# A change to a kernel

A Trainium2 kernel in raw Bass. Each change is traced through the code before it is run; then its result is given, and at the end why.

## The inputs

The reference program's inputs, by name, type and shape:

~~~text
x: float32 [128, 128, 256]
adj: float32 [128, 128, 128]
L0_gnn_W1: float32 [512, 256]
L0_gnn_b1: float32 [512]
L0_gnn_gamma: float32 [512]
L0_gnn_beta: float32 [512]
L0_gnn_W2: float32 [256, 512]
L0_gnn_b2: float32 [256]
L1_gnn_W: float32 [256, 256]
L1_gnn_a: float32 [512, 1]
L2_gnn_Wv: float32 [256, 256]
L2_gnn_bv: float32 [256]
L2_gnn_aw: float32 [512, 1]
L2_gnn_ab: float32 [1]
L2_gnn_Wk: float32 [3, 256, 256]
L2_gnn_bk: float32 [3, 256]
L3_gnn_W_qk: float32 [128, 256]
L3_gnn_W_v: float32 [256, 256]
~~~

## The kernel

This version passes the check below. Parts that the changes do not touch are left out, as marked.

~~~python
from contextlib import ExitStack
# ... lines 2 to 7 stand in the diff
EPS_LN = 1e-5
EPS_SUM = 1e-12
SLOPE = 0.2
NEG_INF = -9.0e15
TINY = 1.2e-38
P = 128
class Round:
    def __init__(self, i, groups, G, steady=False):
        self.i, self.G, self.total, self.steady = i, G, groups * G, steady
        def has(n):
            return steady or 0 <= n < groups
        self.has_next, self.has_front, self.has_mid = has(i + 1), has(i), has(i - 1)
        self.has_late, self.has_tail = has(i - 2), has(i - 3)
    def _value(self, n, k):
        v = n * self.G + k
        if self.steady:
            return v
        return None if v <= 0 else min(v, self.total)
    def next(self, k):
        return self._value(self.i + 1, k)
    def front(self, k):
        return self._value(self.i, k)
    def mid(self, k):
        return self._value(self.i - 1, k)
    def late(self, k):
        return self._value(self.i - 2, k)
    def tail(self, k):
        return self._value(self.i - 3, k)
    def loads(self, n):
        return (n + 1) * 16
def wait(eng, sem, value):
    if value is not None:
        eng.wait_ge(sem, value)
def gnn_stack(nc, x, adjT, w1T, w2T, cols, rows, l1_w, l2_wv, l2_wk, wvT, wqkT, out):
    N, C, D = x.shape
    DH = w1T.shape[1]
    KC = D // P
    HC = DH // P
    G = 4
    GROUPS = N // G
    PAIRS = G // 2
    FIRST_STEADY = 4
    ATT = wqkT.shape[1] // 2
    assert C == P and G * C == 512 and GROUPS > FIRST_STEADY + 1
    K2, K1, K0, KALL = 0, D + 2, 2 * D + 2, 3 * D + 2
    R = {}
    at = 0
    for name, n in (("b2", D), ("a1", D), ("a2", D), ("aw1", D), ("aw2", D), ("bv", D), ("bk0", D), ("bk1", D),
                    ("bk2", D), ("ab", 1)):
        R[name] = (at, n)
        at += n
    ROWS = at
# ... lines 60 to 88 stand in the diff
        adj_l = sb("adj_l", G, C)
        inc_T = sb("inc_T", G, C)
# ... lines 91 to 99 left out
        res0 = sb("res0", G, D)
        deg = sb("deg", 4, G)
# ... lines 102 to 129 stand in the diff
        zb = sb("zb", G, C)
        alT = sb("alT", G, C)
        p1 = sb("p1", G, D)
        p0 = sb("p0", G, D)
# ... lines 134 to 141 stand in the diff
        wex = sb("wex", C)
        wsm = sb("wsm", 4)
# ... lines 144 to 167 stand in the diff
            for i in range(GROUPS - 1, GROUPS + 3):
                body(Round(i, GROUPS, G))
        block = ctx.enter_context(nc.Block())
        def group(t, n):
            if isinstance(n, int):
                return t[n * G:(n + 1) * G].rearrange("g p d -> p g d")
# ... lines 174 to 191 stand in the diff
                    if r.steady or r.i >= 0:
                        wait(sp, S["pen_ready"], r.front(G))
                        wait(sp, S["binc_ready"], r.front(G))
                        sp.dma_start(adj_f[:], group(adjT, r.i + 1)).then_inc(S["adj_f_loaded"], 16)
                        wait(sp, S["h0_ready"], r.front(G))
                        wait(sp, S["xb_ready"], r.front(G))
                        sp.dma_start(x_in[:], group(x, r.i + 1)).then_inc(S["x_loaded"], 16)
                if r.has_tail:
                    wait(sp, S["x4_ready"], r.tail(G))
                    sp.dma_start(group(out, r.i - 3), x4[:]).then_inc(S["stored"], 16)
                if r.has_mid:
                    wait(sp, S["al_ready"], r.mid(G))
                    wait(sp, S["ak_ready"], r.late(G))
                    sp.dma_start(adj_l[:], adj_m[:]).then_inc(S["adj_l_loaded"], 16)
                    sp.wait_ge(S["adj_l_loaded"], r.loads(r.i - 1))
                if r.has_front:
                    sp.dma_start(adj_m[:], group(adjT, r.i)).then_inc(S["adj_m_loaded"], 16)
# ... lines 209 to 211 left out
        def _(pe):
            def product(dst, lhsT, rhs, chunks):
# ... lines 214 to 240 stand in the diff
                    wait(pe, S["vb_ready"], r.mid(2 * (g // 2) + 2))
                    product(ps[:, g // 2, (g % 2) * (C + 1):(g % 2 + 1) * (C + 1)],
# ... lines 243 to 245 left out
            def next_d(r):
                pe.wait_ge(S["s_copied"], r.next(2))
                pe.wait_ge(S["deg_ready"], r.next(G))
                for g in range(G):
                    last = spread(ps[:, 0, g * C:(g + 1) * C], deg[:, 3, g:g + 1])
                last.then_inc(S["rd_spread"], G)
            def next_y(r):
                for c in range(KC):
# ... lines 254 to 258 left out
                    for g in range(G):
                        pe.wait_ge(S["gt_ready"], r.next(G))
                        pe.wait_ge(S["h0_ready"], r.next(g + 1))
                        last = product(ps[:, 1 + c, g * C:(g + 1) * C], lambda k: h0[:, g, c * P:(c + 1) * P],
                                       lambda k: gt[:, g, :], 1)
                    last.then_inc(S["yT_ready"], 2)
            U_BANKS = (5, 6, 7, 1)
            def front_w1(r, hc):
# ... lines 267 to 279 stand in the diff
                        for s_, v_ in free[g // 2]:
                            wait(pe, s_, v_)
                    for c in range(KC):
                        last = pe.transpose(ps[:, banks[g // 2], ((g % 2) * KC + c) * P:((g % 2) * KC + c + 1) * P],
                                            h[:, g, c * P:(c + 1) * P], ident[:])
# ... lines 285 to 300 stand in the diff
                pe.wait_ge(S["sij_ready"], r.mid(G))
                wait(pe, S["hst_ready"], r.front(G))
                for g in range(G):
                    last = spread(ps[:, 0, g * C:(g + 1) * C], sij[:, g, 1:2])
                last.then_inc(S["b2_spread"], G)
            Z_BANKS = (3, 5)
            def front_w2(r, b):
                for g in (2 * b, 2 * b + 1):
# ... lines 309 to 313 left out
                    product(ps[:, Z_BANKS[b], (g % 2) * D:(g % 2 + 1) * D], lambda c: hT[:, c, g * C:(g + 1) * C],
                            lambda c: w2_sb[:, c, :], HC).then_inc(S["zr_ready"], 1)
# ... lines 316 to 328 stand in the diff
                    pe.wait_ge(S["p2_copied"], r.mid(g + 1))
                    wait(pe, *free[g])
                    product(ps[:, g, 0:D + 1], lambda c: alT[:, g, :], lambda c: p2[:, g, :],
                            1).then_inc(S["ap_ready"], 1)
            VQK_BANKS = (6, 7, 3, 2)
            def late_vqk(r, g):
# ... lines 335 to 342 stand in the diff
                    product(ps[:, 4 + g // 2, (g % 2) * D:(g % 2 + 1) * D], lambda c: gt[:, g, :],
                            lambda c: z[:, g, :], 1).then_inc(S["c2_ready"], 1)
            def mid_az(r):
                for g in range(G):
                    pe.wait_ge(S["z1_ready"], r.mid(g + 1 if g > 1 else 2))
                    product(ps[:, g // 2, (g % 2) * D:(g % 2 + 1) * D], lambda c: alT[:, g, :],
                            lambda c: p1[:, g, :], 1).then_inc(S["az_ready"], 1)
# ... lines 350 to 365 stand in the diff
                for g in range(G):
                    last = spread(ps[:, 2, g * C:(g + 1) * C], wh12[:, g, 0:1])
# ... lines 368 to 389 left out
            def body(r):
                for hc in range(HC):
                    if r.has_front:
                        front_w1(r, hc)
# ... lines 394 to 400 stand in the diff
                if r.has_mid:
# ... lines 402 to 421 left out
                if r.has_mid:
# ... lines 423 to 429 stand in the diff
                    mid_p0(r, 1)
                if r.has_front:
# ... lines 432 to 446 left out
                if r.has_front:
# ... lines 448 to 455 stand in the diff
                return act.activation(dst, src, ACT.Copy, scale=scale)
            def copy_vqk(r, g, b):
# ... lines 458 to 466 stand in the diff
                    scaled(p0[:, g, :], ps[:, 2 + b, (g % 2) * D:(g % 2 + 1) * D],
                           rs[:, 2, g:g + 1]).then_inc(S["p0_copied"], 1)
            def body(r):
                for hc, b in enumerate((5, 6, 7, 1)):
                    if r.has_front:
                        act.wait_ge(S["u_ready"], r.front(hc + 1))
                        act.activation(hT[:, hc, :], ps[:, b, :], ACT.Relu,
                                       bias=cols_sb[:, 0, hc:hc + 1]).then_inc(S["hT_ready"], 1)
                    if hc == 0 and r.has_tail:
                        act.wait_ge(S["wmax_ready"], r.tail(G))
                        act.activation(wex[0:G, :], ps[0:G, 3, 256:256 + C], ACT.Exp, bias=wsm[0:G, 0:1],
                                       accum_out=wsm[0:G, 1:2]).then_inc(S["wex_ready"], G)
# ... lines 479 to 485 stand in the diff
                        scaled(p2[:, g, 0:D], ps[:, 4 + g, 0:D], rs[:, 2, g:g + 1]).then_inc(S["p2_copied"], 1)
                    for g in range(G):
# ... lines 488 to 507 stand in the diff
                    act.wait_ge(S["nmr_ready"], r.next(G))
                    wait(act, S["res0_ready"], r.front(G))
# ... lines 510 to 512 left out
                if r.has_mid:
                    copy_p0(r, 0)
# ... lines 515 to 521 stand in the diff
                if r.has_next:
                    for b in range(PAIRS):
# ... lines 524 to 529 left out
                    copy_vqk(r, 3, 2)
# ... lines 531 to 537 stand in the diff
                if r.has_front:
                    act.wait_ge(S["rz_ready"], r.front(G))
# ... lines 540 to 543 left out
                if r.has_front:
                    for b in range(PAIRS):
# ... lines 546 to 552 stand in the diff
                pool.wait_ge(ready, value)
# ... lines 554 to 560 stand in the diff
                pool.affine_select(ident[:], ident[:], [[-1, P]], ALU.not_equal, 1.0, base=0,
                                   channel_multiplier=1).then_inc(S["consts_made"], 1)
                pool.memset(mean_w[:], 1.0 / DH).then_inc(S["consts_made"], 1)
# ... lines 564 to 569 stand in the diff
                    for hc in range(HC):
                        pool.wait_ge(S["hT_ready"], r.front(hc + 1))
                        pool.tensor_tensor(sq[:, hc, :], hT[:, hc, :], hT[:, hc, :], ALU.mult).then_inc(S["sq_step"], 1)
# ... lines 573 to 576 left out
                    pool.tensor_tensor(sq[:, 0:2, :], sq[:, 0:2, :], sq[:, 2:4, :], ALU.add).then_inc(S["sq_half"], G)
                    pool.wait_ge(S["sq_half"], r.front(G))
                    pool.tensor_tensor(sq[:, 0, :], sq[:, 0, :], sq[:, 1, :], ALU.add).then_inc(S["sq_done"], G)
# ... lines 580 to 586 left out
                    pool.tensor_tensor(alT[:], zb[:], adj_m[:], ALU.mult).then_inc(S["al_ready"], G)
# ... lines 588 to 602 left out
                if r.has_mid:
                    for b in range(PAIRS):
                        s = slice(2 * b, 2 * b + 2)
                        pool.wait_ge(S["p0_copied"], r.mid(2 * b + 2))
                        pool.tensor_tensor(p0[:, s, :], p0[:, s, :], bk[:].rearrange("p (a d) -> p a d", a=1)
# ... lines 608 to 661 stand in the diff
                        dve.wait_ge(st, value(g))
# ... lines 663 to 676 left out
            def centred(layer, src, dst, value, st, ag, done, before=None):
                def tail(g):
                    dve.wait_ge(ag, value(g + 1))
                    dve.tensor_scalar(dst[:, g, :], src[:, g, :], mv[:, layer, g, 0:1], 0.0, ALU.subtract,
                                      ALU.max).then_inc(done, 1)
                moments(layer, src, value, st, ag, before, tail)
# ... lines 683 to 733 left out
                dve.tensor_scalar(sjc[:], sij[:, :, 0], c0[:, 3:4], None, ALU.add).then_inc(S["sjc_ready"], G)
            def mid_logits(r):
                dve.wait_ge(S["zb_ready"], r.mid(G))
                dve.scalar_tensor_tensor(zb[:], zb[:], SLOPE, zb[:], ALU.mult, ALU.max).then_inc(S["lb_ready"], G)
# ... lines 738 to 749 left out
                dve.tensor_tensor(hs[:], hT[:, 0:2, :], hT[:, 2:4, :], ALU.add).then_inc(S["hs_half"], G)
                dve.wait_ge(S["hs_half"], r.front(G))
                dve.tensor_tensor(hs[:, 0, :], hs[:, 0, :], hs[:, 1, :], ALU.add).then_inc(S["hs_done"], G)
# ... lines 753 to 757 left out
                dve.tensor_tensor(hmean[:, 0, :], hst[:, :, 0], hst[:, :, 0], ALU.mult).then_inc(S["hm_a"], G)
                dve.wait_ge(S["hm_a"], r.front(G))
                dve.tensor_tensor(hmean[:, 1, :], hst[:, :, 1], hmean[:, 0, :], ALU.subtract).then_inc(S["hm_b"], G)
                dve.wait_ge(S["hm_b"], r.front(G))
                dve.tensor_scalar(hmean[:, 2, :], hmean[:, 1, :], 0.0, None, ALU.max).then_inc(S["hvar_ready"], G)
# ... lines 763 to 768 left out
            def front_ln1(r):
                def residual(g):
                    if g % 2 == 0:
                        dve.wait_ge(S["res0_ready"], r.front(g + 2))
                        dve.wait_ge(S["c2_ready"], r.front(g + 2))
# ... lines 774 to 780 stand in the diff
                    dve.wait_ge(S["az_ready"], r.mid(2 * (g // 2) + 2))
# ... lines 782 to 788 left out
            def front_logits(r):
                dve.wait_ge(S["b1_spread"], r.front(G))
                for g in range(G):
# ... lines 792 to 801 stand in the diff
                dve.tensor_tensor(wh12[:], ps[:, 4:8, D:D + 2], rs[:, 1, :].rearrange("p (g a) -> p g a", a=1)
                                  .broadcast_to((P, G, 2)), ALU.mult).then_inc(S["wh12_ready"], G)
# ... lines 804 to 808 left out
                dve.tensor_tensor(rz[:, 1, :], rz[:, 0, :], rs[:, 1, :], ALU.mult).then_inc(S["rz_ready"], G)
# ... lines 810 to 814 left out
                dve.tensor_reduce(wrow[:], qak[:], AX_X, ALU.add).then_inc(S["w_ready"], G)
            def tail_max(r):
                dve.wait_ge(S["wT_ready"], r.tail(G))
                dve.tensor_reduce(wsm[0:G, 0:1], ps[0:G, 3, 256:256 + C], AX_X, ALU.max,
                                  negate=True).then_inc(S["wmax_ready"], G)
# ... lines 820 to 824 left out
            def tail_out(r):
# ... lines 826 to 828 left out
                if r.steady or r.i > 3:
                    dve.wait_ge(S["stored"], r.loads(r.i - 4))
# ... lines 831 to 836 stand in the diff
                if r.has_mid:
                    mid_elu(r)
# ... lines 839 to 857 stand in the diff
                    next_prepare(r)
                if r.has_front:
                    front_z(r, 1)
# ... lines 861 to 869 stand in the diff
                    front_columns(r)
# ... lines 871 to 882 left out
                if r.has_mid:
# ... lines 884 to 891 stand in the diff
    from concourse import mybir as _mybir
# ... lines 893 to 920 left out
~~~

## The check

Each version is built for the chip and then run in the instruction-level simulator with its race detector on. The run must end, and the outputs must be finite and agree with the reference within bounds. A version can fail by a data race, a semaphore race, a deadlock, NaN or inf, wrong values, a read of memory that it has not written, or a refusal by the build. The simulator fills memory that was never written with NaN and refuses most reads of bytes that still belong to an earlier tile.

## Change 1, to the kernel above

~~~diff
--- before.py
+++ after.py
@@ -2,6 +2,7 @@
 import concourse.bass as bass
 from concourse import mybir
 F32 = mybir.dt.float32
+F32R = mybir.dt.float32r
 ALU = mybir.AluOpType
 ACT = mybir.ActivationFunctionType
 AX_X = mybir.AxisListType.X
@@ -60,29 +61,26 @@
     with ExitStack() as ctx:
         def sb(name, *shape):
             return ctx.enter_context(nc.sbuf_tensor(name, [P, *shape], F32))
+        def split(name, *shape):
+            return [ctx.enter_context(nc.sbuf_tensor(f"{name}_{part}", [P, *shape], F32R)) for part in ("hi", "lo")]
         def sem(name):
             return ctx.enter_context(nc.semaphore(name))
         ps = ctx.enter_context(nc.psum_tensor("ps", [P, 8, 512], F32))
         ident = sb("ident", P)
         ones = sb("ones", P)
         mean_w = sb("mean_w", P)
+        c0 = sb("c0", 5)
         neg_half = sb("neg_half", G)
-        w1_sb = sb("w1_sb", KC, DH)
-        w2_raw = sb("w2_raw", HC, D)
+        w1s = split("w1", KC, DH)
         w2_sb = sb("w2_sb", HC, D)
-        beta_rep = sb("beta_rep", HC, P)
         cols_sb = sb("cols_sb", 3, HC)
-        rows_sb = ctx.enter_context(nc.sbuf_tensor("rows_sb", [1, ROWS], F32))
         b2m1 = sb("b2m1", D)
         bw = sb("bw", D)
-        vec = sb("vec", 5, D)
         bk = sb("bk", D)
-        c0 = sb("c0", 4)
-        scrap = sb("scrap", D)
-        wl1 = sb("wl1", KC, D + 2)
-        wv_raw = sb("wv_raw", KC, D)
-        wl2 = sb("wl2", KC, KALL)
-        wl3 = sb("wl3", KC, D + 2 * ATT)
+        att_cols = sb("att_cols", KC, 4)
+        wl1s = split("wl1", KC, D + 2)
+        wl2s = split("wl2", KC, KALL)
+        wl3s = split("wl3", KC, D + 2 * ATT)
         x_in = sb("x_in", G, D)
         adj_f = sb("adj_f", G, C)
         adj_m = sb("adj_m", G, C)
@@ -102,28 +100,26 @@
         s_sb = sb("s_sb", G, C)
         gt = sb("gt", G, C)
         nmr = sb("nmr", 2, G)
-        yT = sb("yT", KC, G * C)
+        yTs = split("yT", KC, G * C)
         hT = sb("hT", HC, G * C)
-        sq = sb("sq", HC, G * C)
-        hs = sb("hs", 2, G * C)
+        hsq = sb("hsq", HC + 2, G * C)
+        sq, hs = hsq[:, 0:HC, :], hsq[:, HC:HC + 2, :]
         hst = sb("hst", G, 2)
         hmean = sb("hmean", 3, G)
         z = sb("z", G, D)
         x1 = sb("x1", G, D)
-        h1 = sb("h1", G, D)
-        h1T = sb("h1T", G, KC, C)
+        h = sb("h", G, D)
+        h1Ts = split("h1T", G, KC, C)
         wh12 = sb("wh12", G, 2)
         q = sb("q", G, C)
         qmax = sb("qmax", 3, G)
-        lr = sb("lr", G, C)
         pT = sb("pT", G, C)
         zsum = sb("zsum", G)
         rz = sb("rz", 2, G)
         wh = sb("wh", G, D)
         el = sb("el", G, D)
         x2 = sb("x2", G, D)
-        h2 = sb("h2", G, D)
-        h2T = sb("h2T", G, KC, C)
+        h2Ts = split("h2T", G, KC, C)
         p2 = sb("p2", G, D + 1)
         sij = sb("sij", G, 2)
         sjc = sb("sjc", G)
@@ -134,8 +130,7 @@
         rsum = sb("rsum", 2, G)
         x3n = sb("x3n", G, D)
         x3 = sb("x3", G, D)
-        h3 = sb("h3", G, D)
-        h3T = sb("h3T", G, KC, C)
+        h3Ts = split("h3T", G, KC, C)
         vqk = sb("vqk", G, D + 2 * ATT)
         qak = sb("qak", G, ATT)
         wrow = sb("wrow", G)
@@ -144,24 +139,42 @@
         wn = sb("wn", G)
         wcol = sb("wcol", G)
         x4 = sb("x4", G, D)
+        def stage(buffer, dims, *sizes):
+            flat = buffer[:].rearrange("p a b -> p (a b)")
+            n = 1
+            for v in sizes:
+                n *= v
+            return flat[:, 0:n].rearrange(f"p ({dims}) -> p {dims}", **dict(zip(dims.split()[:-1], sizes)))
+        raw_rows = hsq[:].rearrange("p a b -> p (a b)")[:, 0:ROWS]
+        raw_w1 = stage(x2, "c n", KC, DH)
+        raw_w2 = stage(x4, "c n", HC, D)
+        raw_l1 = stage(p1, "c n", KC, D)
+        raw_wv = stage(h, "c n", KC, D)
+        raw_wk = stage(hT, "k c n", 3, KC, D)
+        raw_l3 = stage(x3n, "c n", KC, D + 2 * ATT)
+        beta_rep = stage(zb, "c n", HC, P)
+        scrap = stage(el, "n", D)
         names = """
-        x_loaded adj_f_loaded adj_m_loaded adj_l_loaded stored weights_loaded rows_loaded
-        consts_made zeros_made pool_zero rows_spread rows_used w2_scaled beta_spread w2_mean w2_ready set_dve set_step
+        x_loaded adj_f_loaded adj_m_loaded adj_l_loaded stored weights_loaded rows_loaded b2_loaded
+        consts_made zeros_made pool_zero rows_used w2_scaled beta_spread w2_mean w2_ready set_dve set_pool weights_hi weights_lo folded q_scaled
         counted clamped inv_b binc_ready pen_ready x_read
         st0 ag0 h0_ready var0 rs0_ready xb_ready
         s_ready s_copied deg_a deg_b deg_ready rd_spread gt_ready nm0 nmr_ready filled res0_ready
-        yT_ready yT_copied u_ready hT_ready sq_step sq_half sq_done hs_half hs_done hsums_ready zr_ready hst_ready hm_a hm_b hm_c hvar_ready vare_h rsh_ready z_ready
+        yT_ready yT_copied yT_lo u_ready hT_ready sq_step sq_half sq_done hs_half hs_done hsums_ready zr_ready hst_ready hm_a hm_b hm_c hvar_ready vare_h rsh_ready z_ready
         c2_ready x1_ready st1 ag1 h1_ready var1 rs1_ready
-        h1T_ready h1T_copied wh_ready wh12_ready b1_spread q_ready qm_a qm_b qm_c lz lr_ready pT_ready rz_a rz_ready whs_ready
+        h1T_ready h1T_copied h1T_lo wh_ready wh12_ready b1_spread q_ready qm_a qm_b qm_c lz lr_ready pT_ready rz_a rz_ready whs_ready
         att_ready el_ready ea_ready x2_ready
-        st2 ag2 h2_ready var2 rs2_ready h2T_ready h2T_copied p2_ready p2_copied sij_ready sjc_ready b2_spread zb_ready lb_ready eb_ready al_ready
+        st2 ag2 h2_ready var2 rs2_ready h2T_ready h2T_copied h2T_lo p2_ready p2_copied sij_ready sjc_ready b2_spread zb_ready lb_ready eb_ready al_ready
         p1_ready p1_copied ap_ready rsum_a rsum_ready z1_ready p0_ready p0_copied p0b_ready az_ready vb_ready x3_ready x3_moved
-        st3 ag3 h3_ready var3 rs3_ready h3T_ready h3T_copied vqk_ready vqk_copied ak_ready qak_ready w_ready
+        st3 ag3 h3_ready var3 rs3_ready h3T_ready h3T_copied h3T_lo vqk_ready vqk_copied ak_ready qak_ready w_ready
         wT_ready wmax_ready wex_ready wz_ready wn_ready wback_ready wcol_ready x4_ready
         """.split()
         S = {n: sem(n) for n in names}
-        def rounds(eng, body):
-            for i in range(-1, FIRST_STEADY):
+        def rounds(eng, body, setup=None):
+            body(Round(-1, GROUPS, G))
+            if setup:
+                setup()
+            for i in range(FIRST_STEADY):
                 body(Round(i, GROUPS, G))
             with eng.Fori(FIRST_STEADY, GROUPS - 1) as i:
                 body(Round(i, GROUPS, G, steady=True))
@@ -174,18 +187,20 @@
             return t[bass.ds(n * G, G)].rearrange("g p d -> p g d")
         @block.sync
         def _(sp):
+            def chunked(w):
+                return w.rearrange("(c p) n -> p c n", p=P)
+            def spread_row(name):
+                a, n = R[name]
+                return rows[:, a:a + n].broadcast_to((P, n))
             sp.dma_start(adj_f[:], group(adjT, 0)).then_inc(S["adj_f_loaded"], 16)
             sp.dma_start(x_in[:], group(x, 0)).then_inc(S["x_loaded"], 16)
-            sp.dma_start(rows_sb[:], rows).then_inc(S["rows_loaded"], 16)
-            for dst, src in ((cols_sb[:], cols), (w2_raw[:], w2T.rearrange("(c p) n -> p c n", p=P)),
-                             (w1_sb[:], w1T.rearrange("(c p) n -> p c n", p=P)),
-                             (wl1[:, :, 0:D], l1_w.rearrange("(c p) n -> p c n", p=P)),
-                             (wv_raw[:], l2_wv.rearrange("(c p) n -> p c n", p=P)),
-                             (wl2[:, :, K2:K2 + D], l2_wk[2].rearrange("(c p) n -> p c n", p=P)),
-                             (wl2[:, :, K1:K1 + D], l2_wk[1].rearrange("(c p) n -> p c n", p=P)),
-                             (wl2[:, :, K0:K0 + D], l2_wk[0].rearrange("(c p) n -> p c n", p=P)),
-                             (wl3[:, :, 0:D], wvT.rearrange("(c p) n -> p c n", p=P)),
-                             (wl3[:, :, D:], wqkT.rearrange("(c p) n -> p c n", p=P))):
+            sp.dma_start(b2m1[:], spread_row("b2")).then_inc(S["b2_loaded"], 16)
+            for dst, src in ((raw_w1, chunked(w1T)), (raw_l1, chunked(l1_w)), (raw_w2, chunked(w2T)), (cols_sb[:], cols)):
+                sp.dma_start(dst, src).then_inc(S["weights_loaded"], 16)
+            sp.dma_start(raw_rows, rows.broadcast_to((P, ROWS))).then_inc(S["rows_loaded"], 16)
+            for dst, src in ((raw_wk[:, 0], chunked(l2_wk[2])), (raw_wk[:, 1], chunked(l2_wk[1])),
+                             (raw_wk[:, 2], chunked(l2_wk[0])), (raw_wv, chunked(l2_wv)),
+                             (raw_l3[:, :, 0:D], chunked(wvT)), (raw_l3[:, :, D:], chunked(wqkT))):
                 sp.dma_start(dst, src).then_inc(S["weights_loaded"], 16)
             def body(r):
                 if r.has_next:
@@ -214,27 +229,22 @@
                 for c in range(chunks):
                     last = pe.matmul(dst, lhsT(c), rhs(c), start=(c == 0), stop=(c == chunks - 1))
                 return last
+            def split_product(dst, lhsT, rhs, chunks, late, lo_ready):
+                order = ((0, 0), (0, 1), (1, 0)) if late == 0 else ((0, 0), (1, 0), (0, 1))
+                passes = [(a, b, c) for a, b in order for c in range(chunks)]
+                for k, (a, b, c) in enumerate(passes):
+                    if k == 2 * chunks:
+                        wait(pe, *lo_ready)
+                    last = pe.matmul(dst, lhsT(a, c), rhs(b, c), start=(k == 0), stop=(k == len(passes) - 1))
+                return last
             def setup():
-                pe.wait_ge(S["consts_made"], 4)
-                pe.wait_ge(S["rows_loaded"], 16)
-                for k, name in enumerate(("b2", "a1", "a2", "aw1", "aw2", "bv")):
-                    a, n = R[name]
-                    pe.matmul(ps[:, k, 0:n], ones[0:1, :], rows_sb[:, a:a + n],
-                              start=True, stop=True).then_inc(S["rows_spread"], 1)
-                for k in range(3):
-                    a, n = R[f"bk{k}"]
-                    last = pe.matmul(ps[:, 6, 0:n], ones[0:1, :], rows_sb[:, a:a + n], start=(k == 0), stop=(k == 2))
-                last.then_inc(S["rows_spread"], 1)
-                a, n = R["ab"]
-                pe.matmul(ps[:, 7, 0:n], ones[0:1, :], rows_sb[:, a:a + n],
-                          start=True, stop=True).then_inc(S["rows_spread"], 1)
-                pe.wait_ge(S["rows_used"], 8)
                 pe.wait_ge(S["beta_spread"], HC)
-                product(ps[:, 0, 0:D], lambda c: beta_rep[:, c, :], lambda c: w2_raw[:, c, :],
+                pe.wait_ge(S["w2_scaled"], HC)
+                product(ps[:, 3, 0:D], lambda c: beta_rep[:, c, :], lambda c: raw_w2[:, c, :],
                         HC).then_inc(S["w2_mean"], 1)
-                product(ps[:, 1, 0:D], lambda c: mean_w[:], lambda c: w2_sb[:, c, 0:D], HC).then_inc(S["w2_mean"], 1)
-                pe.wait_ge(S["w2_ready"], 1)
+                product(ps[:, 4, 0:D], lambda c: mean_w[:], lambda c: w2_sb[:, c, 0:D], HC).then_inc(S["w2_mean"], 1)
                 pe.wait_ge(S["set_dve"], 1)
+                pe.wait_ge(S["set_pool"], 1)
             def next_s(r):
                 for g in range(G):
                     pe.wait_ge(S["binc_ready"], r.next(g + 1))
@@ -267,13 +277,14 @@
                 pe.wait_ge(S["yT_copied"], r.front(G))
                 if hc < 3:
                     wait(pe, S["whs_ready"], r.mid(hc + 2))
-                product(ps[:, U_BANKS[hc], :], lambda c: w1_sb[:, c, hc * P:(hc + 1) * P],
-                        lambda c: yT[:, c, :], KC).then_inc(S["u_ready"], 1)
+                split_product(ps[:, U_BANKS[hc], :], lambda a, c: w1s[a][:, c, hc * P:(hc + 1) * P],
+                              lambda b, c: yTs[b][:, c, :], KC,
+                              1, (S["yT_lo"], r.front(G))).then_inc(S["u_ready"], 1)
             def late_h3(r, b):
-                transposes(h3, S["h3_ready"], r.late, (1, 2), S["h3T_ready"],
+                transposes(S["h3_ready"], r.late, (1, 2), S["h3T_ready"],
                            (((S["p1_copied"], r.mid(2)), (S["hT_ready"], r.front(G))), ((S["p1_copied"], r.mid(G)),)),
                            (2 * b, 2 * b + 1))
-            def transposes(h, h_ready, value, banks, ready, free, graphs=range(G)):
+            def transposes(h_ready, value, banks, ready, free, graphs=range(G)):
                 for g in graphs:
                     pe.wait_ge(h_ready, value(g + 1))
                     if g % 2 == 0:
@@ -285,16 +296,20 @@
                     last.then_inc(ready, 1)
             def mid_p2(r):
                 for g in range(G):
-                    pe.wait_ge(S["h2T_copied"], r.mid(2 * (g // 2) + 2 if g else G))
+                    pe.wait_ge(S["h2T_copied"], r.mid(2 * (g // 2) + 2))
+                    if g == 0:
+                        pe.wait_ge(S["h2T_lo"], r.mid(G))
                     if g:
                         wait(pe, S["hT_ready"], r.front(g))
-                    product(ps[:, 4 + g, 0:D + 2], lambda c: h2T[:, g, c, :],
-                            lambda c: wl2[:, c, K2:K2 + D + 2], KC).then_inc(S["p2_ready"], 1)
+                    split_product(ps[:, 4 + g, 0:D + 2], lambda a, c: h2Ts[a][:, g, c, :],
+                                  lambda b, c: wl2s[b][:, c, K2:K2 + D + 2], KC,
+                                  0, (S["h2T_lo"], r.mid(2 * (g // 2) + 2))).then_inc(S["p2_ready"], 1)
             def mid_p1(r):
                 for g in range(G):
                     wait(pe, S["hT_ready"], r.front(G))
-                    product(ps[:, 1 + g // 2, (g % 2) * D:(g % 2 + 1) * D], lambda c: h2T[:, g, c, :],
-                            lambda c: wl2[:, c, K1:K1 + D], KC).then_inc(S["p1_ready"], 1)
+                    split_product(ps[:, 1 + g // 2, (g % 2) * D:(g % 2 + 1) * D], lambda a, c: h2Ts[a][:, g, c, :],
+                                  lambda b, c: wl2s[b][:, c, K1:K1 + D], KC,
+                                  0, (S["h2T_lo"], r.mid(G))).then_inc(S["p1_ready"], 1)
                     if r.has_front:
                         front_sums(r, g)
             def mid_b2(r):
@@ -316,13 +331,13 @@
             def front_sums(r, g):
                 pe.wait_ge(S["hs_done"], r.front(G))
                 pe.wait_ge(S["sq_done"], r.front(G))
-                wait(pe, S["h2T_copied"], r.mid(2))
+                wait(pe, S["h2T_lo"], r.mid(2))
                 for k, t in enumerate((hs, sq)):
                     last = product(ps[:, 0, 2 * g + k:2 * g + k + 1], lambda c: t[:, 0, g * C:(g + 1) * C],
                                    lambda c: ones[:, 0:1], 1)
                 last.then_inc(S["hsums_ready"], 1)
             def mid_ap(r):
-                free = ((S["zb_ready"], r.mid(G)), (S["h3T_copied"], r.late(2)), (S["h3T_copied"], r.late(G)),
+                free = ((S["zb_ready"], r.mid(G)), (S["h3T_lo"], r.late(2)), (S["h3T_lo"], r.late(G)),
                         (S["z_ready"], r.front(2)))
                 for g in range(G):
                     pe.wait_ge(S["al_ready"], r.mid(G))
@@ -335,8 +350,9 @@
                 pe.wait_ge(S["h3T_copied"], r.late(2 * (g // 2) + 2))
                 wait(pe, *((S["p2_copied"], r.mid(3)), (S["p2_copied"], r.mid(G)), (S["p0_copied"], r.mid(G)),
                            (S["q_ready"], r.front(G)))[g])
-                product(ps[:, VQK_BANKS[g], 0:D + 2 * ATT], lambda c: h3T[:, g, c, :], lambda c: wl3[:, c, :],
-                        KC).then_inc(S["vqk_ready"], 1)
+                split_product(ps[:, VQK_BANKS[g], 0:D + 2 * ATT], lambda a, c: h3Ts[a][:, g, c, :],
+                              lambda b, c: wl3s[b][:, c, :], KC,
+                              0, (S["h3T_lo"], r.late(2 * (g // 2) + 2))).then_inc(S["vqk_ready"], 1)
             def front_c2(r):
                 for g in range(G):
                     pe.wait_ge(S["z_ready"], r.front(2 * (g // 2) + 2))
@@ -350,16 +366,18 @@
             def mid_p0(r, b):
                 for g in (2 * b, 2 * b + 1):
                     pe.wait_ge(S["z1_ready"], r.mid(G))
-                    product(ps[:, 2 + g // 2, (g % 2) * D:(g % 2 + 1) * D], lambda c: h2T[:, g, c, :],
-                            lambda c: wl2[:, c, K0:K0 + D], KC).then_inc(S["p0_ready"], 1)
+                    split_product(ps[:, 2 + g // 2, (g % 2) * D:(g % 2 + 1) * D], lambda a, c: h2Ts[a][:, g, c, :],
+                                  lambda b, c: wl2s[b][:, c, K0:K0 + D], KC,
+                                  0, (S["h2T_lo"], r.mid(G))).then_inc(S["p0_ready"], 1)
             def front_wh(r):
-                free = ((S["x1_ready"], r.front(2)), (S["x1_ready"], r.front(G)), (S["h1T_copied"], r.front(2)),
-                        (S["h1T_copied"], r.front(G)))
+                free = ((S["x1_ready"], r.front(2)), (S["x1_ready"], r.front(G)), (S["h1T_lo"], r.front(2)),
+                        (S["h1T_lo"], r.front(G)))
                 for g in range(G):
                     pe.wait_ge(S["h1T_copied"], r.front(2 * (g // 2) + 2))
                     wait(pe, *free[g])
-                    product(ps[:, 4 + g, 0:D + 2], lambda c: h1T[:, g, c, :], lambda c: wl1[:, c, :],
-                            KC).then_inc(S["wh_ready"], 1)
+                    split_product(ps[:, 4 + g, 0:D + 2], lambda a, c: h1Ts[a][:, g, c, :],
+                                  lambda b, c: wl1s[b][:, c, :], KC,
+                                  0, (S["h1T_lo"], r.front(2 * (g // 2) + 2))).then_inc(S["wh_ready"], 1)
             def front_b1(r):
                 pe.wait_ge(S["wh12_ready"], r.front(G))
                 wait(pe, S["p0_copied"], r.mid(2))
@@ -394,7 +412,7 @@
                     if hc == 2 and r.has_tail:
                         tail_turn(r)
                 if r.has_mid:
-                    transposes(h2, S["h2_ready"], r.mid, (0, 4), S["h2T_ready"],
+                    transposes(S["h2_ready"], r.mid, (0, 4), S["h2T_ready"],
                                (((S["x2_ready"], r.mid(2)),), ((S["x2_ready"], r.mid(G)),)))
                 if r.has_front:
                     front_w2(r, 0)
@@ -423,7 +441,7 @@
                     mid_az(r)
                     mid_p0(r, 0)
                 if r.has_front:
-                    transposes(h1, S["h1_ready"], r.front, (6, 7), S["h1T_ready"],
+                    transposes(S["h1_ready"], r.front, (6, 7), S["h1T_ready"],
                                (((S["vqk_copied"], r.late(1)), (S["hT_ready"], r.front(G))),
                                 ((S["vqk_copied"], r.late(2)),)))
                 if r.has_mid:
@@ -448,8 +466,8 @@
                     front_att(r)
                 if r.has_late:
                     late_turn(r)
-            setup()
-            rounds(pe, body)
+            pe.wait_ge(S["consts_made"], 4)
+            rounds(pe, body, setup)
         @block.scalar
         def _(act):
             def scaled(dst, src, scale):
@@ -458,9 +476,12 @@
                 act.wait_ge(S["rs3_ready"], r.late(G))
                 act.wait_ge(S["vqk_ready"], r.late(g + 1))
                 scaled(vqk[:, g, :], ps[:, b, 0:D + 2 * ATT], rs[:, 3, g:g + 1]).then_inc(S["vqk_copied"], 1)
+            def copy_h3T(r, b):
+                act.wait_ge(S["h3T_ready"], r.late(2 * b + 2))
+                act.activation(h3Ts[0][:, 2 * b:2 * b + 2], ps[:, 1 + b, :], ACT.Copy).then_inc(S["h3T_copied"], 2)
             def copy_yT(r, c):
                 act.wait_ge(S["yT_ready"], r.next(2 * c + 2))
-                act.activation(yT[:, c, :], ps[:, 1 + c, :], ACT.Copy).then_inc(S["yT_copied"], 2)
+                act.activation(yTs[0][:, c, :], ps[:, 1 + c, :], ACT.Copy).then_inc(S["yT_copied"], 2)
             def copy_p0(r, b):
                 act.wait_ge(S["p0_ready"], r.mid(2 * b + 2))
                 for g in (2 * b, 2 * b + 1):
@@ -479,7 +500,7 @@
                 if r.has_mid:
                     for p, b in enumerate((0, 4)):
                         act.wait_ge(S["h2T_ready"], r.mid(2 * p + 2))
-                        act.activation(h2T[:, 2 * p:2 * p + 2], ps[:, b, :],
+                        act.activation(h2Ts[0][:, 2 * p:2 * p + 2], ps[:, b, :],
                                        ACT.Copy).then_inc(S["h2T_copied"], 2)
                     act.wait_ge(S["sij_ready"], r.mid(G))
                     for g in range(G):
@@ -488,20 +509,22 @@
                         act.wait_ge(S["p1_ready"], r.mid(2 * (g // 2) + 2))
                         scaled(p1[:, g, :], ps[:, 1 + g // 2, (g % 2) * D:(g % 2 + 1) * D],
                                rs[:, 2, g:g + 1]).then_inc(S["p1_copied"], 1)
+                if r.has_late:
+                    copy_h3T(r, 0)
+                if r.has_mid:
                     act.wait_ge(S["sjc_ready"], r.mid(G))
                     act.wait_ge(S["b2_spread"], r.mid(G))
                     for g in range(G):
                         act.activation(zb[:, g, :], ps[:, 0, g * C:(g + 1) * C], ACT.Identity,
                                        bias=sjc[:, g:g + 1]).then_inc(S["zb_ready"], 1)
+                if r.has_late:
+                    copy_h3T(r, 1)
+                if r.has_mid:
                     act.wait_ge(S["lb_ready"], r.mid(G))
                     act.activation(zb[:], zb[:], ACT.Exp).then_inc(S["eb_ready"], G)
                 if r.has_late:
                     wait(act, S["x4_ready"], r.tail(G))
                     act.activation(x3[:], x3n[:], ACT.Copy).then_inc(S["x3_moved"], G)
-                    for b in range(PAIRS):
-                        act.wait_ge(S["h3T_ready"], r.late(2 * b + 2))
-                        act.activation(h3T[:, 2 * b:2 * b + 2], ps[:, 1 + b, :],
-                                       ACT.Copy).then_inc(S["h3T_copied"], 2)
                     copy_vqk(r, 0, 6)
                     copy_vqk(r, 1, 7)
                 if r.has_next:
@@ -515,7 +538,7 @@
                 if r.has_front:
                     for b in range(PAIRS):
                         act.wait_ge(S["h1T_ready"], r.front(2 * b + 2))
-                        act.activation(h1T[:, 2 * b:2 * b + 2], ps[:, 6 + b, :],
+                        act.activation(h1Ts[0][:, 2 * b:2 * b + 2], ps[:, 6 + b, :],
                                        ACT.Copy).then_inc(S["h1T_copied"], 2)
                 if r.has_mid:
                     copy_p0(r, 1)
@@ -531,7 +554,7 @@
                 if r.has_front:
                     act.wait_ge(S["lr_ready"], r.front(G))
                     for g in range(G):
-                        act.activation(pT[:, g, :], lr[:, g, :], ACT.Exp, bias=qmax[:, 2, g:g + 1],
+                        act.activation(pT[:, g, :], pT[:, g, :], ACT.Exp, bias=qmax[:, 2, g:g + 1],
                                        accum_out=zsum[:, g:g + 1]).then_inc(S["pT_ready"], 1)
                 if r.has_next:
                     copy_yT(r, 0)
@@ -546,7 +569,19 @@
                         act.wait_ge(S["att_ready"], r.front(2 * b + 2))
                         act.activation(el[:, 2 * b:2 * b + 2, :], ps[:, 4 * b, :],
                                        ACT.Exp).then_inc(S["el_ready"], 2)
-            rounds(act, body)
+            def setup():
+                act.wait_ge(S["weights_loaded"], 160)
+                act.activation(w1s[0][:], raw_w1, ACT.Copy).then_inc(S["weights_hi"], 1)
+                act.activation(wl1s[0][:, :, 0:D], raw_l1, ACT.Copy).then_inc(S["weights_hi"], 1)
+                for k, at in enumerate((K2, K1, K0)):
+                    act.activation(wl2s[0][:, :, at:at + D], raw_wk[:, k], ACT.Copy).then_inc(S["weights_hi"], 1)
+                act.activation(wl3s[0][:, :, 0:D], raw_l3[:, :, 0:D], ACT.Copy).then_inc(S["weights_hi"], 1)
+                scaled(raw_l3[:, :, D:D + ATT], raw_l3[:, :, D:D + ATT], float(ATT) ** -0.5).then_inc(S["q_scaled"], 1)
+                act.wait_ge(S["q_scaled"], 1)
+                act.activation(wl3s[0][:, :, D:], raw_l3[:, :, D:], ACT.Copy).then_inc(S["weights_hi"], 1)
+                act.wait_ge(S["set_dve"], 1)
+                act.wait_ge(S["set_pool"], 1)
+            rounds(act, body, setup)
         @block.gpsimd
         def _(pool):
             def rsqrt(layer, src, ready, value, mid, done):
@@ -554,7 +589,7 @@
                 pool.tensor_scalar(var_e[:, layer, :], src, EPS_LN, None, ALU.add).then_inc(mid, G)
                 pool.wait_ge(mid, value)
                 pool.tensor_tensor(rs[:, layer, :], var_e[:, layer, :], neg_half[:], ALU.pow).then_inc(done, G)
-            def setup():
+            def constants():
                 pool.memset(ones[:], 1.0).then_inc(S["consts_made"], 1)
                 pool.memset(ident[:], 0.0).then_inc(S["pool_zero"], 1)
                 pool.wait_ge(S["pool_zero"], 1)
@@ -564,6 +599,21 @@
                 pool.memset(neg_half[:], -0.5).then_inc(S["consts_made"], 1)
                 pool.memset(p2[:, :, D:D + 1], 1.0).then_inc(S["consts_made"], 1)
                 pool.wait_ge(S["consts_made"], 5)
+                pool.wait_ge(S["b2_loaded"], 16)
+                pool.tensor_scalar(b2m1[:], b2m1[:], -1.0, None, ALU.add).then_inc(S["rows_used"], 1)
+                pool.wait_ge(S["rows_used"], 1)
+            def setup():
+                def low(hi, lo, raw, n):
+                    pool.wait_ge(S["weights_hi"], n)
+                    pool.tensor_tensor(lo, raw, hi, ALU.subtract).then_inc(S["weights_lo"], 1)
+                low(w1s[0][:], w1s[1][:], raw_w1, 1)
+                low(wl1s[0][:, :, 0:D], wl1s[1][:, :, 0:D], raw_l1, 2)
+                for k, at in enumerate((K2, K1, K0)):
+                    low(wl2s[0][:, :, at:at + D], wl2s[1][:, :, at:at + D], raw_wk[:, k], 3 + k)
+                low(wl3s[0][:], wl3s[1][:], raw_l3, 7)
+                pool.wait_ge(S["weights_lo"], 6)
+                pool.memset(c0[:, 4:5], 0.0).then_inc(S["set_pool"], 1)
+                pool.wait_ge(S["set_pool"], 1)
                 pool.wait_ge(S["set_dve"], 1)
             def body(r):
                 if r.has_front:
@@ -608,54 +658,60 @@
                                            .broadcast_to((P, 2, D)), ALU.add).then_inc(S["p0b_ready"], 2)
                 if r.has_front:
                     rsqrt(1, mv[:, 1, :, 1], S["ag1"], r.front(G), S["var1"], S["rs1_ready"])
-            setup()
-            rounds(pool, body)
+            constants()
+            rounds(pool, body, setup)
         @block.vector
         def _(dve):
+            def low(parts, where, src):
+                return dve.tensor_tensor(parts[1][where], src, parts[0][where], ALU.subtract)
             def setup():
-                dve.wait_ge(S["rows_spread"], 8)
-                dve.tensor_scalar(b2m1[:], ps[:, 0, 0:D], -1.0, None, ALU.add).then_inc(S["rows_used"], 1)
-                for k in range(5):
-                    dve.tensor_copy(vec[:, k, :], ps[:, 1 + k, 0:D]).then_inc(S["rows_used"], 1)
-                dve.tensor_copy(bk[:], ps[:, 6, 0:D]).then_inc(S["rows_used"], 1)
-                dve.tensor_copy(c0[:, 0:1], ps[:, 7, 0:1]).then_inc(S["rows_used"], 1)
                 dve.wait_ge(S["weights_loaded"], 160)
+                dve.wait_ge(S["rows_loaded"], 16)
                 dve.wait_ge(S["consts_made"], 5)
                 for c in range(HC):
-                    dve.tensor_scalar(w2_sb[:, c, 0:D], w2_raw[:, c, :], cols_sb[:, 1, c:c + 1], None,
-                                      ALU.mult).then_inc(S["w2_scaled"], 1)
-                    dve.wait_ge(S["w2_scaled"], c + 1)
                     dve.tensor_scalar(beta_rep[:, c, :], ones[:], cols_sb[:, 2, c:c + 1], None,
                                       ALU.mult).then_inc(S["beta_spread"], 1)
-                dve.wait_ge(S["rows_used"], 8)
-                step = [0]
+                    dve.tensor_scalar(w2_sb[:, c, 0:D], raw_w2[:, c, :], cols_sb[:, 1, c:c + 1], None,
+                                      ALU.mult).then_inc(S["w2_scaled"], 1)
+                def row(name):
+                    a, n = R[name]
+                    return raw_rows[:, a:a + n]
+                dve.tensor_tensor(bk[:], row("bk0"), row("bk1"), ALU.add).then_inc(S["folded"], 1)
+                dve.wait_ge(S["folded"], 1)
+                dve.tensor_tensor(bk[:], bk[:], row("bk2"), ALU.add).then_inc(S["folded"], 1)
+                dve.wait_ge(S["folded"], 2)
+                step = [2]
                 def dot(dst, a, b):
-                    dve.tensor_tensor_reduce(scrap[:], a, b, 1.0, 0.0, ALU.mult, ALU.add,
-                                             dst).then_inc(S["zeros_made"], 1)
+                    dve.tensor_tensor_reduce(scrap, a, b, 1.0, 0.0, ALU.mult, ALU.add, dst).then_inc(S["folded"], 1)
                     step[0] += 1
-                    dve.wait_ge(S["zeros_made"], step[0])
+                    dve.wait_ge(S["folded"], step[0])
                 for c in range(KC):
-                    dot(wl1[:, c, D:D + 1], wl1[:, c, 0:D], vec[:, 0, :])
-                    dot(wl1[:, c, D + 1:D + 2], wl1[:, c, 0:D], vec[:, 1, :])
-                    dot(wl2[:, c, K2 + D:K2 + D + 1], wv_raw[:, c, :], vec[:, 2, :])
-                    dot(wl2[:, c, K2 + D + 1:K2 + D + 2], wv_raw[:, c, :], vec[:, 3, :])
-                dot(c0[:, 1:2], vec[:, 4, :], vec[:, 2, :])
-                dot(c0[:, 2:3], vec[:, 4, :], vec[:, 3, :])
-                dve.scalar_tensor_tensor(c0[:, 3:4], c0[:, 0:1], c0[:, 1:2], c0[:, 2:3], ALU.add,
-                                         ALU.add).then_inc(S["zeros_made"], 1)
-                dve.tensor_scalar(wl3[:, :, D:D + ATT], wl3[:, :, D:D + ATT], float(ATT) ** -0.5, None,
-                                  ALU.mult).then_inc(S["zeros_made"], 1)
-                dve.wait_ge(S["zeros_made"], step[0] + 2)
+                    dot(att_cols[:, c, 0:1], raw_l1[:, c, :], row("a1"))
+                    dot(att_cols[:, c, 1:2], raw_l1[:, c, :], row("a2"))
+                    dot(att_cols[:, c, 2:3], raw_wv[:, c, :], row("aw1"))
+                    dot(att_cols[:, c, 3:4], raw_wv[:, c, :], row("aw2"))
+                for parts, at, k in ((wl1s, D, 0), (wl2s, K2 + D, 2)):
+                    dve.tensor_copy(parts[0][:, :, at:at + 2], att_cols[:, :, k:k + 2]).then_inc(S["folded"], 1)
+                    step[0] += 1
+                    dve.wait_ge(S["folded"], step[0])
+                    dve.tensor_tensor(parts[1][:, :, at:at + 2], att_cols[:, :, k:k + 2], parts[0][:, :, at:at + 2],
+                                      ALU.subtract).then_inc(S["folded"], 1)
+                    step[0] += 1
+                dot(c0[:, 1:2], row("bv"), row("aw1"))
+                dot(c0[:, 2:3], row("bv"), row("aw2"))
+                dve.tensor_tensor(c0[:, 3:4], c0[:, 1:2], c0[:, 2:3], ALU.add).then_inc(S["folded"], 1)
+                dve.wait_ge(S["folded"], step[0] + 1)
+                dve.tensor_tensor(c0[:, 3:4], c0[:, 3:4], row("ab"), ALU.add).then_inc(S["folded"], 1)
+                dve.wait_ge(S["folded"], step[0] + 2)
                 dve.wait_ge(S["w2_mean"], 2)
-                dve.tensor_copy(bw[:], ps[:, 0, 0:D]).then_inc(S["rows_used"], 1)
+                dve.tensor_copy(bw[:], ps[:, 3, 0:D]).then_inc(S["w2_ready"], 1)
                 for c in range(HC):
-                    dve.tensor_tensor(w2_sb[:, c, 0:D], w2_sb[:, c, 0:D], ps[:, 1, 0:D],
-                                      ALU.subtract).then_inc(S["w2_scaled"], 1)
-                dve.wait_ge(S["w2_scaled"], 2 * HC)
-                dve.wait_ge(S["rows_used"], 9)
-                dve.memset(c0[:, 0:1], 0.0).then_inc(S["w2_ready"], 1)
-                dve.wait_ge(S["w2_ready"], 1)
+                    dve.tensor_tensor(w2_sb[:, c, 0:D], w2_sb[:, c, 0:D], ps[:, 4, 0:D],
+                                      ALU.subtract).then_inc(S["w2_ready"], 1)
+                dve.wait_ge(S["w2_ready"], HC + 1)
                 dve.memset(c0[:, 1:2], 0.0).then_inc(S["set_dve"], 1)
+                dve.wait_ge(S["set_dve"], 1)
+                dve.wait_ge(S["set_pool"], 1)
             def moments(layer, src, value, st, ag, before=None, tail=None):
                 for g in range(G + 2):
                     if 1 <= g <= G:
@@ -774,7 +830,7 @@
                         dve.tensor_tensor(x1[:, g:g + 2, :], ps[:, 4 + g // 2, :].rearrange("p (g d) -> p g d", g=2),
                                           res0[:, g:g + 2, :], ALU.add).then_inc(S["x1_ready"], 2)
                         dve.wait_ge(S["x1_ready"], r.front(g + 2))
-                centred(1, x1, h1, r.front, S["st1"], S["ag1"], S["h1_ready"], residual)
+                centred(1, x1, h, r.front, S["st1"], S["ag1"], S["h1_ready"], residual)
             def mid_vb(r, b):
                 for g in (2 * b, 2 * b + 1):
                     dve.wait_ge(S["p0b_ready"], r.mid(2 * (g // 2) + 2))
@@ -792,10 +848,10 @@
                     dve.scalar_tensor_tensor(q[:, g, :], ps[:, 2, g * C:(g + 1) * C], wh12[:, g, 1:2], pen[:, g, :],
                                              ALU.add, ALU.add).then_inc(S["q_ready"], 1)
                 dve.wait_ge(S["q_ready"], r.front(G))
-                dve.scalar_tensor_tensor(lr[:], q[:], SLOPE, q[:], ALU.mult, ALU.max).then_inc(S["lz"], G)
+                dve.scalar_tensor_tensor(pT[:], q[:], SLOPE, q[:], ALU.mult, ALU.max).then_inc(S["lz"], G)
             def front_max(r):
                 dve.wait_ge(S["lz"], r.front(G))
-                dve.tensor_reduce(qmax[:, 2, :], lr[:], AX_X, ALU.max, negate=True).then_inc(S["lr_ready"], G)
+                dve.tensor_reduce(qmax[:, 2, :], pT[:], AX_X, ALU.max, negate=True).then_inc(S["lr_ready"], G)
             def front_columns(r):
                 dve.wait_ge(S["rs1_ready"], r.front(G))
                 dve.wait_ge(S["wh_ready"], r.front(G))
@@ -831,6 +887,15 @@
                 for g in range(G):
                     dve.scalar_tensor_tensor(x4[:, g, :], vqk[:, g, 0:D], wcol[:, g:g + 1], x3[:, g, :], ALU.mult,
                                              ALU.add).then_inc(S["x4_ready"], 1)
+            SPLIT_PAIR = "p (g c n) -> p g c n"
+            def pair(b):
+                return slice(None), slice(2 * b, 2 * b + 2)
+            def front_low(r, b):
+                dve.wait_ge(S["h1T_copied"], r.front(2 * b + 2))
+                low(h1Ts, pair(b), ps[:, 6 + b, :].rearrange(SPLIT_PAIR, c=KC, g=2)).then_inc(S["h1T_lo"], 2)
+            def late_low(r, b):
+                dve.wait_ge(S["h3T_copied"], r.late(2 * b + 2))
+                low(h3Ts, pair(b), ps[:, 1 + b, :].rearrange(SPLIT_PAIR, c=KC, g=2)).then_inc(S["h3T_lo"], 2)
             def body(r):
                 if r.has_tail:
                     tail_max(r)
@@ -839,19 +904,29 @@
                 if r.has_tail:
                     tail_norm(r)
                 if r.has_mid:
-                    centred(2, x2, h2, r.mid, S["st2"], S["ag2"], S["h2_ready"])
+                    dve.wait_ge(S["h1T_ready"], r.mid(G))
+                    centred(2, x2, h, r.mid, S["st2"], S["ag2"], S["h2_ready"])
                 if r.has_tail:
                     tail_out(r)
-                if r.has_late:
-                    centred(3, x3n, h3, r.late, S["st3"], S["ag3"], S["h3_ready"])
+                if r.has_mid:
+                    for b in range(PAIRS):
+                        dve.wait_ge(S["h2T_copied"], r.mid(2 * b + 2))
+                        low(h2Ts, pair(b), ps[:, 4 * b, :].rearrange(SPLIT_PAIR, c=KC, g=2)).then_inc(S["h2T_lo"], 2)
                 if r.has_front:
                     front_hs(r)
+                if r.has_late:
+                    wait(dve, S["h2T_ready"], r.mid(G))
+                    centred(3, x3n, h, r.late, S["st3"], S["ag3"], S["h3_ready"])
                 if r.has_mid:
                     mid_columns(r)
                 if r.has_front:
                     front_variance(r)
+                if r.has_late:
+                    late_low(r, 0)
                 if r.has_mid:
                     mid_logits(r)
+                if r.has_late:
+                    late_low(r, 1)
                 if r.has_front:
                     front_z(r, 0)
                 if r.has_next:
@@ -861,9 +936,13 @@
                 if r.has_mid:
                     mid_z1(r)
                 if r.has_front:
+                    wait(dve, S["h3T_ready"], r.late(G))
                     front_ln1(r)
+                    front_low(r, 0)
                 if r.has_mid:
                     mid_vb(r, 0)
+                if r.has_front:
+                    front_low(r, 1)
                 if r.has_mid:
                     mid_vb(r, 1)
                 if r.has_front:
@@ -884,8 +963,11 @@
                     mid_x3(r)
                 if r.has_late:
                     late_weights(r)
-            setup()
-            rounds(dve, body)
+                if r.has_next:
+                    for c in range(KC):
+                        dve.wait_ge(S["yT_copied"], r.next(2 * c + 2))
+                        low(yTs, (slice(None), c), ps[:, 1 + c, :]).then_inc(S["yT_lo"], 2)
+            rounds(dve, body, setup)
 def kernel(**inputs):
     import numpy as _np
     import concourse.bacc as _bacc
~~~

### Trace

1. Hunks in order.
   - F32R is added, and `split` makes hi/lo pairs for w1, wl1, wl2, wl3, yT, h1T, h2T and h3T.
   - `h1`, `h2`, `h3` become one `h`. `lr` merges into `pT`. `sq` and `hs` become views of `hsq`.
   - Raw weights are staged in x2, x4, p1, h, hT, x3n, zb, el and hsq.
   - `rounds` runs round -1 before `setup`.
   - SP loads b2 alone, then ten weight DMAs and the rows.
   - PE gets `split_product`, set-up in banks 3 and 4, and `_lo` waits.
   - ACT writes the hi parts, moves the h3T copies earlier, and gains a setup.
   - Pool gains `constants` and the low weight parts.
   - DVE gets a new setup, reordered rounds, and low parts read from PSUM banks 0, 4, 6, 7, 1 and 2.

2. Staging sizes, taking D=256, DH=512 (KC=2, HC=4). raw_w1 is 1024 floats in x2 (1024). raw_w2 is 1024 in x4. raw_l1 and raw_wv are 512 each in 1024. raw_wk is 1536 in hT (2048). Rows are 9·256+1=2305 in hsq (3072). beta_rep is 512 in zb (512). raw_l3 is 2(D+2·ATT), at most 1024 because one vqk output fits a bank. All fit. Removed tensors roughly offset the added lo halves, so space does not grow materially.

3. Set-up counts. `weights_loaded` gets 4+6=10 DMAs, 160, and every reader waits for exactly the full total. `weights_hi` reaches 1 (w1), 2 (wl1), 5 (wl2), 6 and 7 (wl3). Pool waits 1, 2, 3, 4, 5, 7, and `weights_lo` reaches 6, as waited. The in-place q scale is followed by `act.wait_ge(S["q_scaled"], 1)`, and Pool reads raw_l3 only after hi 7. `folded`: 2 adds, 8 dots to 10, copy/subtract pairs to 14, dots 15 and 16, then waits 17 and 18. Every count agrees, including `w2_ready` = HC+1.

4. Could a staged buffer be reused while still being read? ACT writes hT at i=0 and DVE/Pool write x2 and sq. All of them wait on `set_dve` and `set_pool` first. `set_pool` follows weights_lo 6, hence ACT's hi 7; `set_dve` follows `w2_mean` 2, hence PE's reads of zb and x4, and DVE's own reads of rows, h and p1. Closed for the rounds from 0. In round -1 only `has_next` work runs; its printed writes go to other buffers (`yTs`). Some next-round lines are left out.

5. Is anything used in round -1 before its set-up? PE waits `consts_made` 4, covering ones, ident and mean_w. b2m1 is loaded under its own semaphore and reduced by Pool before Pool's rounds. DVE now waits `consts_made` 5 only in setup; whether its left-out next lines read a constant cannot be seen. bw, w2 and c0 belong to later stages where printed: c0[:, 3:4] is read in the mid stage.

6. PE set-up banks 3 and 4: are earlier readers finished? PE waits `beta_spread`, which DVE raises after its round -1, whose end waits `yT_copied`. DVE reads both banks only after `w2_mean` 2. The subtract on w2_sb follows PE's read through the same wait. Closed.

7. Coverage of new operands: wl1 columns 0:D by ACT/Pool, D:D+2 by DVE; wl2 likewise with K2+D:K2+D+2; wl3 by two hi writes and one lo write. No column of either half is unwritten. PE pairs F32R with F32R, and the remaining `product` calls pair F32 with F32. Pool's new operands are all SBUF; PSUM is read by DVE, with one PSUM input each time. The Trainium skill's PSUM page allows VectorE to read it and bars GpSimd.

8. `split_product` with late=0 runs (hi,hi), (hi,lo), (lo,hi); the wait falls at k=4, first lo of lhsT. With late=1 the third pass is the first lo of rhs, waiting `yT_lo`. Start at k=0 and stop at k=5 bracket one group. Closed.

9. Single `h`, hand-run. i=0: front_ln1 writes it after DVE's dots finished on raw_wv. i=1: centred 2 waits `h1T_ready` mid(G)=4, so group 0 was transposed. Then front_ln1 waits `h3T_ready` late(G), which is None; but the low step already waited `h2T_copied` 4, after the transposes. Middle: centred 3 waits `h2T_ready`, front_ln1 waits `h3T_ready`. Drain i=GROUPS+1: mid(G) clamps to total; the earlier h3 was read, since late_low waited `h3T_copied`. No overwrite is open.

10. Bank collision or early overwrite against the new DVE reads? The Trainium skill's PSUM page says engines sharing bank and quadrant must be kept apart.
    - Bank 0: front_sums waits `h2T_lo` mid(2); mid_b2 waits sij_ready, raised later by DVE.
    - Bank 4: mid_p2 g=0 waits `h2T_lo` mid(G).
    - Banks 6, 7: front_wh waits `h1T_lo` 2 and G.
    - Banks 1, 2 after h3T: mid_ap waits `h3T_lo`; without mid, vqk g=3 on bank 2 follows the earlier waits on late(G).
    - Bank 1 after yT: `U_BANKS[3]` comes after hc=0, whose third pass waited yT_lo for all of it.
    - ACT's copy precedes each DVE read through `_copied`. Different halves are in different banks.

11. Could the SBUF halves be overwritten while read? ACT's next hi write waits for the next transposes or next_y, which PE issues after its former products; that page and the tensor page say matmuls complete in program order. DVE's read of the old hi ends before `_lo`, for which PE waited. Closed.

12. `pT` in place: DVE writes leaky logits, reduces after `lz`, and ACT exponentiates after `lr_ready`. Might PE still read the old pT? x2 comes from el, and el waits `att_ready`; mid_elu runs at the start of the round, although its lines are left out. h2T and later waits also follow PE's attention in its order.

13. Deadlock in a middle round? DVE: centred 2, tail_out, h2 low. PE reaches the h2 transposes after tail_turn, which needs only tail_norm, earlier on DVE. ACT copies h2T before p2. PE mid_p2 then gets h2T_lo. DVE front_hs, centred 3, mid_columns follow. ACT: p1, h3T pair 0, zb, h3T pair 1, Exp. DVE late_low(0) needs pair 0 only, mid_logits needs zb, late_low(1) needs pair 1, and Exp needs lb. PE needs h3_ready, given earlier, and p1_copied. front_low(0), mid_vb(0), front_low(1) follow ACT's copies of p0 and h1T. The final yT low waits on ACT copies that need earlier DVE results where printed. No cycle is found.

14. Numerics: the lo parts restore what rounding to F32R drops; only lo·lo is omitted, so error should stay small. Nothing printed fails. The riskiest new access is DVE's read of bank 4 before mid_p2, closed by `pe.wait_ge(S["h2T_lo"], r.mid(G))`. Remaining doubt lies in left-out next-round lines. A pass is the forecast.

Verdict before the run: it passes the check (chance of passing: 77 in 100).

### Result

The version passed the check.

## Why change 1 passed

A near version failed with a semaphore race:

~~~text
SemaphoreRace: Activation (I-2689) waits for semaphore $120 folded >= 1, which can be met by Activation (I-2687) (incremented it to 1) and also by DVE (I-3699) (incremented it to 2): on hardware the wait may pass after either.
~~~

From that version to this one:

~~~diff
--- before.py
+++ after.py
@@ -157,5 +157,5 @@
         names = """
         x_loaded adj_f_loaded adj_m_loaded adj_l_loaded stored weights_loaded rows_loaded b2_loaded
-        consts_made zeros_made pool_zero rows_used w2_scaled beta_spread w2_mean w2_ready set_dve set_pool weights_hi weights_lo folded
+        consts_made zeros_made pool_zero rows_used w2_scaled beta_spread w2_mean w2_ready set_dve set_pool weights_hi weights_lo folded q_scaled
         counted clamped inv_b binc_ready pen_ready x_read
         st0 ag0 h0_ready var0 rs0_ready xb_ready
@@ -577,6 +577,6 @@
                     act.activation(wl2s[0][:, :, at:at + D], raw_wk[:, k], ACT.Copy).then_inc(S["weights_hi"], 1)
                 act.activation(wl3s[0][:, :, 0:D], raw_l3[:, :, 0:D], ACT.Copy).then_inc(S["weights_hi"], 1)
-                scaled(raw_l3[:, :, D:D + ATT], raw_l3[:, :, D:D + ATT], float(ATT) ** -0.5).then_inc(S["folded"], 1)
-                act.wait_ge(S["folded"], 1)
+                scaled(raw_l3[:, :, D:D + ATT], raw_l3[:, :, D:D + ATT], float(ATT) ** -0.5).then_inc(S["q_scaled"], 1)
+                act.wait_ge(S["q_scaled"], 1)
                 act.activation(wl3s[0][:, :, D:], raw_l3[:, :, D:], ACT.Copy).then_inc(S["weights_hi"], 1)
                 act.wait_ge(S["set_dve"], 1)
@@ -678,8 +678,8 @@
                     return raw_rows[:, a:a + n]
                 dve.tensor_tensor(bk[:], row("bk0"), row("bk1"), ALU.add).then_inc(S["folded"], 1)
+                dve.wait_ge(S["folded"], 1)
+                dve.tensor_tensor(bk[:], bk[:], row("bk2"), ALU.add).then_inc(S["folded"], 1)
                 dve.wait_ge(S["folded"], 2)
-                dve.tensor_tensor(bk[:], bk[:], row("bk2"), ALU.add).then_inc(S["folded"], 1)
-                dve.wait_ge(S["folded"], 3)
-                step = [3]
+                step = [2]
                 def dot(dst, a, b):
                     dve.tensor_tensor_reduce(scrap, a, b, 1.0, 0.0, ALU.mult, ALU.add, dst).then_inc(S["folded"], 1)
~~~

The easiest place to break was the new set-up, where ACT, Pool and DVE work on the weights at once. ACT scales the q columns of `raw_l3` in place, then copies them into `wl3s[0][:, :, D:]`, so the copy must wait for the scale itself.

The line that holds this is `act.wait_ge(S["q_scaled"], 1)`. In the printed code only that scale increments `q_scaled`, so only its completion can meet the wait.

The near version counted the scale on `folded`, which DVE also increments with its first `bk` add. Its message names the pair: ACT's wait for `folded >= 1` "can be met by Activation (I-2687)" and "also by DVE (I-3699)". Had DVE's increment come first, the copy could have read columns not yet scaled; that outcome was not run.

In the passing version `folded` belongs to DVE alone. Its counts drop by one: waits 1 and 2 around the two `bk` adds, `step = [2]`, 10 after eight dots, 14 after the two copy/subtract pairs, 16 after two more dots, then waits 17 and 18.

The deciding rule comes from the message: a wait must not be able to pass after either of two different increments when neither is ordered after the other.

The trace in hindsight. The forecast was right. Step 3 decided it for set-up: it paired the scale with `act.wait_ge(S["q_scaled"], 1)` and recounted `folded` to 18, which agrees with the code. It checked totals but did not ask which engines increment each semaphore, the question on which the near version failed.



Steps 4, 5, 10, 11, 12 and 13 rest partly on left-out lines: next-round writes and constants, the increment of `sij_ready`, the place of `next_y`, the old readers of `pT`, and the full wait chain. For the simulator the pass settles the doubts about races, deadlock and values in steps 9 to 14; it does not settle them for the chip.

To carry over. When set-up work moves to several engines that run at once, list for every semaphore which engines increment it, and check that no wait can pass before every increment it is meant for, as well as that the totals agree.
